# A change to a kernel

A Trainium2 kernel in Tile for eight cores. Each change is traced through the code before it is run; then its result is given, and at the end why.

## The reference

~~~python
import numpy as np
import jax
import jax.numpy as jnp
def _softmax(x, axis=-1):
    return jax.nn.softmax(x, axis=axis)
def _gelu(x):
    return jax.nn.gelu(x, approximate=True)
def _silu(x):
    return jax.nn.silu(x)
def _sigmoid(x):
    return jax.nn.sigmoid(x)
def _layernorm(x, axis=-1, eps=1e-5):
    m = jnp.mean(x, axis=axis, keepdims=True)
    v = jnp.var(x, axis=axis, keepdims=True)
    return (x - m) / jnp.sqrt(v + eps)
def _scatter_add(tgt, idx, src, axis=0):
    return tgt.at[idx].add(src)
def _segment_sum(src, seg, n):
    return jax.ops.segment_sum(src, seg, n)
kernel_name = 'mk_conv_seq_d1_conv_nhwc512_a6ee92'
def setup_float32(seed: int = 0):
    np.random.seed(seed)
    _w = jnp.asarray
    def _rec_inputs():
        import jax
        import jax.numpy as jnp
        _gk = jax.random.key(0)
        x = 7.22e-05 + 1 * jax.random.normal(jax.random.fold_in(_gk, 1), (16, 32, 32, 512), jnp.float32)
        return x
    x = _rec_inputs()
    def _L0_conv_setup():
        import jax, jax.numpy as jnp
        import numpy as np
        N_HEADS = 8
        D_HEAD = 64
        SCALE = D_HEAD ** (-0.5)
        key = jax.random.key(0)
        k1, k2, k3 = jax.random.split(key, 3)
        B, H, W, C = (16, 32, 32, 512)
        ft = jax.random.normal(k1, (B, H, W, C), dtype=jnp.float32)
        w_qkv = jax.random.normal(k2, (C, N_HEADS * D_HEAD * 3), dtype=jnp.float32) * C ** (-0.5)
        b_qkv = jnp.zeros((N_HEADS * D_HEAD * 3,), dtype=jnp.float32)
        w_out = jax.random.normal(k3, (N_HEADS * D_HEAD, C), dtype=jnp.float32) * (N_HEADS * D_HEAD) ** (-0.5)
        b_out = jnp.zeros((C,), dtype=jnp.float32)
        return {'ft': ft, 'w_qkv': w_qkv, 'b_qkv': b_qkv, 'w_out': w_out, 'b_out': b_out}
    _L0_conv_all = _L0_conv_setup()
    _L0_conv_in = {k: v for k, v in _L0_conv_all.items() if k in ('w_qkv', 'b_qkv', 'w_out', 'b_out', )}
    del _L0_conv_all
    return {
        "x": x,
        "L0_conv_w_qkv": _L0_conv_in["w_qkv"],
        "L0_conv_b_qkv": _L0_conv_in["b_qkv"],
        "L0_conv_w_out": _L0_conv_in["w_out"],
        "L0_conv_b_out": _L0_conv_in["b_out"],
    }
def reference_float32(x, L0_conv_w_qkv, L0_conv_b_qkv, L0_conv_w_out, L0_conv_b_out):
    import jax
    import jax.numpy as jnp
    def _L0_conv_ref(ft, w_qkv, b_qkv, w_out, b_out):
        import jax, jax.numpy as jnp
        import numpy as np
        N_HEADS = 8
        D_HEAD = 64
        SCALE = D_HEAD ** (-0.5)
        B, H, W, C = ft.shape
        N = H * W
        x = ft.reshape(B, N, C)
        qkv = x @ w_qkv + b_qkv
        qkv = qkv.reshape(B, N, N_HEADS, 3 * D_HEAD)
        q, k, v = jnp.split(qkv, 3, axis=-1)
        attn = jnp.einsum('bxhd,byhd->bxyh', q, k) * SCALE
        attn = jax.nn.softmax(attn, axis=2)
        res = jnp.einsum('bxyh,byhd->bxhd', attn, v)
        res = res.reshape(B, N, N_HEADS * D_HEAD)
        res = res @ w_out + b_out
        res = res + x
        return res.reshape(B, H, W, C)
    def _gn(v, G=32, eps=1e-5):
        B_, H_, W_, C_ = v.shape
        g = v.reshape(B_, H_, W_, G, C_ // G)
        m = jnp.mean(g, axis=(1, 2, 4), keepdims=True)
        s = jnp.var(g, axis=(1, 2, 4), keepdims=True)
        return ((g - m) / jnp.sqrt(s + eps)).reshape(v.shape)
    def _ln_c(v, eps=1e-6):
        m = jnp.mean(v, axis=-1, keepdims=True)
        s = jnp.var(v, axis=-1, keepdims=True)
        return (v - m) / jnp.sqrt(s + eps)
    def _ln_t(v, eps=1e-5):
        m = jnp.mean(v, axis=-1, keepdims=True)
        s = jnp.var(v, axis=-1, keepdims=True)
        return (v - m) / jnp.sqrt(s + eps)
    def _to_tokens(v):
        B_, H_, W_, C_ = v.shape
        return v.reshape(B_, H_ * W_, C_)
    def _from_tokens(t, like):
        return t.reshape(like.shape)
    x = _L0_conv_ref(x, L0_conv_w_qkv, L0_conv_b_qkv, L0_conv_w_out, L0_conv_b_out)
    return x
_drawn_inputs = setup_float32
def setup_float32(seed=0):
    import zlib
    import numpy as np
    out = dict(_drawn_inputs(seed))
    spreads = {'L0_conv_b_qkv': (0.0, 0.1), 'L0_conv_b_out': (0.0, 0.1)}
    factors = {}
    for name, (base, spread) in spreads.items():
        noise = np.random.default_rng([zlib.crc32(name.encode()), seed]).standard_normal(out[name].shape)
        drawn = base * np.exp(spread * noise) if base else spread * noise
        out[name] = jnp.asarray(drawn.astype(out[name].dtype))
    for name, factor in factors.items():
        out[name] = (out[name] * factor).astype(out[name].dtype)
    return out
def setup_inputs():
    return {k: jnp.asarray(v).astype(jnp.bfloat16) for k, v in setup_float32(0).items()}
def reference(**inputs):
    out = reference_float32(**{k: v.astype(jnp.float32) for k, v in inputs.items()})
    return jax.tree.map(lambda v: v.astype(jnp.bfloat16), out)
~~~

## The kernel

This version passes the check below.

~~~python
from concourse import mybir
from concourse.libnrt import PhysicalAddress, get_dma_mask_from_physical, logical_to_physical_core_id
from concourse.masks import make_identity
BF = mybir.dt.bfloat16
F32 = mybir.dt.float32
ALU = mybir.AluOpType
ACTF = mybir.ActivationFunctionType
ET = mybir.EngineType
NB = 2
NH = 8
NP = 4
D = 64
SCALE = D ** -0.5
RMIN, RMAX = 1e-30, 1e25
def input_shard_spec():
    return {"x": (("core_a", "core_b", "hbm"), None, None, None)}
def kernel(tc, ins, outs):
    nc = tc.nc
    x = ins["x"]
    wqkv, bqkv = ins["L0_conv_w_qkv"], ins["L0_conv_b_qkv"]
    wout, bout = ins["L0_conv_w_out"], ins["L0_conv_b_out"]
    out = outs[0]
    xv = x[:, :, :, :].rearrange("b h w c -> (b h w) c").rearrange("(t p) c -> p t c", p=128)
    ov = out[:, :, :, :].rearrange("b h w c -> (b h w) c").rearrange("(r t p) c -> r t p c", r=8, p=128)
    stages = [(2 * s, 2) for s in range(7)] + [(14, 1), (15, 1)]
    stage_of = {t0 + n - 1: s for s, (t0, n) in enumerate(stages)}
    wv = wqkv[:, :].rearrange("(cc p) n -> p cc n", p=128)
    wov = wout[:, :].rearrange("(cc p) n -> p cc n", p=128)
    HALF = (slice(0, 64), slice(64, 128))
    land2 = nc.dram_tensor("reland", [7, 16, 128, 512], BF)
    land = [nc.dram_tensor(f"land{s}", [7, n, 128, 512], BF) for s, (t0, n) in enumerate(stages)]
    with tc.sbuf_pool(name="const", bufs=1) as cst, tc.sbuf_pool(name="work", bufs=2) as wk, \
            tc.psum_pool(name="psum", bufs=1) as ps, \
            tc.collective(replica_groups=[list(range(8))],
                          shared_outs=[t[:, :, :, :] for t in land] + [land2[:, :, :, :], (flags := cst.tile([128, 8, 16], BF, name="flags"))[:]],
                          sems=len(stages) + 2) as coll:
        mm = nc.tensor.matmul
        xs = [[cst.tile([128, 4, 512], BF, name=f"x{b}{h}") for h in range(2)] for b in range(NB)]
        w = [cst.tile([128, 4, 384], BF, name=f"w{p}") for p in range(NP)]
        wo = cst.tile([128, 4, 512], BF, name="wo")
        brow4 = cst.tile([4, 384], BF, name="brow4")
        brow = cst.tile([4, 2, 128], BF, name="brow")
        bvrow = cst.tile([1, 8, 64], BF, name="bvrow")
        borow = cst.tile([1, 512], BF, name="borow")
        ident = cst.tile([128, 128], BF, name="ident")
        make_identity(nc, ident[:])
        def loadw(eng, p):
            eng.dma_start(out=w[p][:], in_=wv[:, :, 384 * p:384 * p + 384])
        for t2 in range(2):
            nc.sync.dma_start(out=xs[0][0][:, 2 * t2:2 * t2 + 2, :], in_=xv[:, 2 * t2:2 * t2 + 2, :])
        loadw(nc.scalar, 0)
        nc.scalar.dma_start(out=brow4[:], in_=bqkv[:].rearrange("(p n) -> p n", p=NP))
        nc.scalar.dma_start(out=bvrow[:], in_=bqkv[:].rearrange("(o h t d) -> t o h d", o=1, h=8, t=3)[2])
        nc.scalar.dma_start(out=borow[:], in_=bout[:].rearrange("(o n) -> o n", o=1))
        nc.sync.dma_start(out=xs[0][1][:], in_=xv[:, 4:8, :])
        for p in range(1, NP):
            loadw(nc.sync, p)
        for h in range(2):
            nc.sync.dma_start(out=xs[1][h][:], in_=xv[:, 8 + 4 * h:12 + 4 * h, :])
        nc.sync.dma_start(out=wo[:], in_=wov)
        warm = cst.tile([128, 640], BF, name="warm")
        nc.vector.memset(warm[:], 0.0)
        ones = cst.tile([1, 128], BF, name="ones")
        nc.vector.memset(ones[:], 1.0)
        bias = cst.tile([128, 2, 4], F32, name="bias")
        bvb = cst.tile([128, 512], F32, name="bvb")
        bob = cst.tile([128, 512], F32, name="bob")
        wqk = [cst.tile([128, 4, 2, 128], BF, name=f"wqk{p}") for p in range(NP)]
        xT = [[cst.tile([128, 4, 512], BF, name=f"xT{b}{h}", tag=f"xT{h}") for h in range(2)] for b in range(NB)]
        QT = [[[cst.tile([128, 512], BF, name=f"q{b}{p}{h}") for h in range(2)] for p in range(NP)] for b in range(NB)]
        KT = [[[cst.tile([128, 512], BF, name=f"k{b}{p}{h}") for h in range(2)] for p in range(NP)] for b in range(NB)]
        V = [[[cst.tile([128, 4, 2, D + 1], BF, name=f"v{b}{p}{h}") for h in range(2)] for p in range(NP)] for b in range(NB)]
        R = [[cst.tile([128, 2, 512], BF, name=f"r{b}{q}") for q in range(4)] for b in range(NB)]
        xb = [[cst.tile([128, 512], F32, name=f"xb{b}{t}") for t in range(8)] for b in range(NB)]
        rc = cst.tile([128, 36, 4], F32, name="rc")
        nc.vector.memset(rc[:], 1.0)
        onecol = cst.tile([128, 1], BF, name="onecol")
        nc.vector.memset(onecol[:], 1.0)
        for b in range(NB):
            for p in range(NP):
                for h in range(2):
                    nc.gpsimd.memset(V[b][p][h][:, :, :, D:D + 1], 1.0)
        TURN = 96
        turn = {"f": 0, "av": 0, "late": False}
        def bank(k, shape, dtype, name):
            return ps.tile(shape, dtype, name=name, tag=f"bank{k}", offset=2048 * k)
        def other(kind, shape, dtype, name):
            turn[kind] += 1
            if turn["late"]:
                return bank({"f": 7, "av": 6}[kind], shape, dtype, name)
            return bank({"f": 6, "av": 4}[kind] + turn[kind] % 2, shape, dtype, name)
        def score(slot, shape):
            return ps.tile(shape, F32, name="s", tag=f"s{slot}", offset=4096 * slot)
        def acc():
            return other("f", [128, 512], F32, "f")
        def accb():
            return other("f", [128, 1024], BF, "fb")
        def f_xT(b, h, t2, eng=None):
            a = accb()
            d = a[:].rearrange("p (c n) -> p c n", c=4)
            for t in range(2):
                for cc in range(4):
                    nc.tensor.transpose(d[:, cc, t * 128:t * 128 + 128], xs[b][h][:, 2 * t2 + t, cc * 128:cc * 128 + 128], ident[:])
            dst = xT[b][h][:, :, 256 * t2:256 * t2 + 256]
            if eng is nc.scalar:
                nc.scalar.copy(dst[:, 2:4], d[:, 2:4])
                nc.vector.tensor_copy(dst[:, 0:2], d[:, 0:2])
            else:
                nc.vector.tensor_copy(dst, d)
            yield
        def f_qk(b, p, kind, h):
            a = acc()
            for cc in range(4):
                mm(a[:], lhsT=wqk[p][:, cc, kind, :], rhs=xT[b][h][:, cc, :], start=cc == 0, stop=cc == 3)
                if cc == 1:
                    yield
            dst = (QT, KT)[kind][b][p][h][:]
            nc.vector.tensor_scalar_add(dst, a[:], bias[:, kind, p:p + 1])
            yield
        def f_v(b, p, h):
            a = acc()
            wsel = w[p][:].rearrange("p c (h t d) -> p c h t d", h=2, t=3)
            for t in range(4):
                for cc in range(4):
                    mm(a[:, t * 128:t * 128 + 128], lhsT=xT[b][h][:, cc, t * 128:t * 128 + 128], rhs=wsel[:, cc, :, 2, :],
                       start=t == 0 and cc == 0, stop=cc == 3, skip_group_check=True)
                if t == 1:
                    yield
            nc.vector.tensor_tensor(V[b][p][h][:, :, :, 0:D], a[:].rearrange("p (t h d) -> p t h d", t=4, h=2),
                                    bvb[:, 128 * p:128 * p + 128].rearrange("p (h d) -> p h d", h=2).unsqueeze(1).to_broadcast([128, 4, 2, D]), op=ALU.add)
            yield
        def run(gen):
            for _ in gen:
                pass
        RT = {}
        made = {}
        slot = [0]
        mine = {}
        lastrt = cst.tile([128, 4, 128], BF, name="lastrt")
        def f_rT(b, t0, n):
            a = accb()
            d = a[:, 0:512 * n].rearrange("p (t c n) -> p t c n", t=n, c=4)
            for t in range(n):
                for hc in range(4):
                    nc.tensor.transpose(d[:, t, hc, :], R[b][(t0 + t) // 2][:, (t0 + t) % 2, hc * 128:hc * 128 + 128], ident[:])
            rt = wk.tile([128, n, 4, 128], BF, name="rt", tag="rt", bufs=3, padded_shape=[128, 2, 4, 128])
            nc.vector.tensor_copy(rt[:], d)
            for t in range(n):
                RT[b, t0 + t] = rt[:, t]
                made[b, t0 + t] = slot[0]
            yield
        def f_out(b, t, redo=None):
            s = next(i for i, (t0, n) in enumerate(stages) if t0 <= 8 * b + t < t0 + n)
            t0, n = stages[s]
            j = 8 * b + t - t0
            if j == 0 and redo is None:
                mine[s] = wk.tile([128, n, 512], BF, name="mine", tag="mine", bufs=9, padded_shape=[128, 2, 512])
            a = acc()
            for hc in range(4):
                mm(a[:], lhsT=RT[b, t][:, hc, :], rhs=wo[:, hc, :], start=hc == 0, stop=hc == 3)
                if hc == 1:
                    yield
            nc.vector.tensor_tensor(mine[s][:, j, :] if redo is None else redo, a[:], xb[b][t][:], op=ALU.add)
            if j == n - 1 and redo is None:
                send(s)
            yield
        def last_T(p0, n):
            tr = bank(free, [128, n, 128], BF, "tr")
            for p in range(p0, p0 + n):
                nc.tensor.transpose(tr[:, p - p0, :], R[1][3][:, 1, p * 128:p * 128 + 128], ident[:])
            nc.vector.tensor_copy(lastrt[:, p0:p0 + n, :], tr[:])
            if p0 == 3:
                guard_send()
        def last_M(p0, n):
            if p0 == 0:
                mine[8] = wk.tile([128, 1, 512], BF, name="mine", tag="mine", bufs=9, padded_shape=[128, 2, 512])
                mine["acc"] = bank(free + 1, [128, 512], F32, "lastacc")
            for p in range(p0, p0 + n):
                mm(mine["acc"][:], lhsT=lastrt[:, p, :], rhs=wo[:, p, :], start=p == 0, stop=p == 3)
            if p0 == 3:
                nc.vector.tensor_tensor(mine[8][:, 0, :], mine["acc"][:], xb[1][7][:], op=ALU.add)
                send(8)
        def root_args(arm):
            root_phys = logical_to_physical_core_id(arm.logical - arm.logical % 8, arm.node_id_4)
            root = PhysicalAddress.from_phys(root_phys, node_id=arm.node_id_4)
            return dict(pid=root.pnc, routing_id=root.rid, dma_engine_mask=get_dma_mask_from_physical(arm.pa.phys, root_phys))
        def root_inc(arm):
            root_phys = logical_to_physical_core_id(arm.logical, arm.node_id_4)
            srcs = [logical_to_physical_core_id(arm.logical + r, arm.node_id_4) for r in range(1, 8)]
            return sum(bin(get_dma_mask_from_physical(src, root_phys)).count("1") for src in srcs)
        def send(s):
            t0, n = stages[s]
            for arm in tc.SwitchCoreId([ET.Pool, ET.SP], n=256):
                rank = arm.logical % 8
                if rank:
                    coll.remote_dma(land[s][rank - 1].rearrange("t p c -> p t c"), mine[s][:], remote_sem=coll.sems[s], **root_args(arm))
                else:
                    if s == 0:
                        coll.wait_entry_barrier(synchronizes=[t[:, :, :, :] for t in land])
                    nc.sync.dma_start(out=ov[0, t0:t0 + n].rearrange("t p c -> p t c"), in_=mine[s][:])
                    coll.wait_inc(coll.sems[s], root_inc(arm), acquire=[land[s][:, :, :, :]])
                    cuts = [0, 7] if s < 5 else [0, 2, 4, 7] if s < 8 else [0, 7]
                    for r0, r1 in zip(cuts, cuts[1:]):
                        nc.sync.dma_start(out=ov[1 + r0:1 + r1, t0:t0 + n].rearrange("r t (a p) c -> r t a (p c)", p=16),
                                          in_=land[s][r0:r1].rearrange("r t (a p) c -> r t a (p c)", p=16))
        def guard_fold():
            rcf = rc[:, 0:35, :].rearrange("p a b -> p (a b)")
            nc.vector.tensor_reduce(rc[:, 35, 2:3], rcf, axis=mybir.AxisListType.X, op=ALU.min)
            nc.vector.tensor_reduce(rc[:, 35, 3:4], rcf, axis=mybir.AxisListType.X, op=ALU.max)
        def guard_send():
            ok = cst.tile([128, 4], F32, name="ok")
            ok1 = cst.tile([128, 1], F32, name="ok1")
            myflag = cst.tile([128, 16], BF, name="myflag")
            nc.vector.tensor_single_scalar(ok[:], rc[:, 35, :], RMIN, op=ALU.is_ge)
            nc.vector.scalar_tensor_tensor(out=ok[:], in0=rc[:, 35, :], scalar=RMAX, in1=ok[:], op0=ALU.is_le, op1=ALU.mult)
            nc.vector.tensor_reduce(ok1[:], ok[:], axis=mybir.AxisListType.X, op=ALU.min)
            nc.vector.tensor_copy(myflag[:], ok1[:].to_broadcast([128, 16]))
            coll.remote_dma_broadcast_einops(flags[:], myflag[:], remote_sem=coll.sems[len(stages)], repeat="R p f -> S p R f")
        def guard_recv():
            coll.wait_inc(coll.sems[len(stages)], 16, acquire=[flags[:]])
            allok = cst.tile([128, 1], BF, name="allok")
            nc.vector.tensor_reduce(allok[:], flags[:].rearrange("p r f -> p (r f)"), axis=mybir.AxisListType.X, op=ALU.min)
            tot = other("av", [1, 1], F32, "tot")
            mm(tot[:], lhsT=allok[:], rhs=onecol[:], start=True, stop=True)
            toti = cst.tile([1, 1], mybir.dt.int32, name="toti")
            nc.vector.tensor_copy(toti[:], tot[:])
            return nc.values_load(toti[0:1, 0:1], min_val=0, max_val=128)
        def safe_path():
            for b in range(NB):
                for p in range(NP):
                    for h in range(2):
                        for t in range(8):
                            s = score(t % 2, [128, 1024])
                            for kh in range(2):
                                mm(s[:, 512 * kh:512 * kh + 512], lhsT=QT[b][p][t // 4][HALF[h], t % 4 * 128:t % 4 * 128 + 128],
                                   rhs=KT[b][p][kh][HALF[h], :], start=True, stop=True)
                            mx = wk.tile([128, 2], F32, name="mx", tag="mx")
                            nc.vector.tensor_reduce(mx[:, 0:1], s[:], axis=mybir.AxisListType.X, op=ALU.max)
                            nc.vector.tensor_single_scalar(mx[:, 1:2], mx[:, 0:1], -SCALE, op=ALU.mult)
                            pq = wk.tile([128, 1024], BF, name="pq", tag="P", bufs=5)
                            nc.scalar.activation(pq[:], s[:], ACTF.Exp, scale=SCALE, bias=mx[:, 1:2])
                            a = accb()
                            for kt in range(8):
                                nc.tensor.transpose(a[:, kt * 128:kt * 128 + 128], pq[:, kt * 128:kt * 128 + 128], ident[:])
                            pt = wk.tile([128, 1024], BF, name="pt", tag="P", bufs=5)
                            nc.vector.tensor_copy(pt[:], a[:])
                            o = other("av", [128, D + 1], F32, "o2")
                            for kt in range(8):
                                mm(o[:], lhsT=pt[:, kt * 128:kt * 128 + 128], rhs=V[b][p][kt // 4][:, kt % 4, h, :], start=kt == 0, stop=kt == 7)
                            r = wk.tile([128, 1], F32, name="r2", tag="r2")
                            nc.vector.reciprocal(r[:], o[:, D:D + 1])
                            c = (2 * p + h) * D
                            nc.vector.tensor_scalar_mul(R[b][t // 2][:, t % 2, c:c + D], o[:, 0:D], r[:])
                for t in range(0, 8, 2):
                    run(f_rT(b, t, 2))
                    for i in (t, t + 1):
                        run(f_out(b, i, xs[b][i // 4][:, i % 4, :]))
            for arm in tc.SwitchCoreId([ET.Pool, ET.SP], n=256):
                rank = arm.logical % 8
                sem = coll.sems[len(stages) + 1]
                for j in range(4):
                    src = xs[j // 2][j % 2]
                    if rank:
                        coll.remote_dma(land2[rank - 1, 4 * j:4 * j + 4].rearrange("t p c -> p t c"), src[:], remote_sem=sem, **root_args(arm))
                    else:
                        nc.sync.dma_start(out=ov[0, 4 * j:4 * j + 4].rearrange("t p c -> p t c"), in_=src[:])
                if rank == 0:
                    coll.wait_inc(sem, 4 * root_inc(arm), acquire=[land2[:, :, :, :]])
                    nc.sync.dma_start(out=ov[1:8], in_=land2[:, :, :, :])
        units = [(0, p, 2 * q, 2) for p in range(NP) for q in range(4)]
        units += [(1, p, 2 * q, 2) for q in range(3) for p in range(NP)]
        units += [(1, p, t, 1) for t in (6, 7) for p in range(NP)]
        steps = [(u, j) for u in range(len(units)) for j in range(2 * units[u][3])]
        free = 2 * ((len(steps) - TURN) % 3)
        P = {}
        AV = {}
        ready = {}
        def qk(i):
            u, j = steps[i]
            b, p, t0, n = units[u]
            nk = 4 // n
            s = score(i % 2 if i < TURN else (i - TURN) % 3, [128, 2, nk, 128 * n])
            for k in range(nk):
                kt = nk * j + k
                for h in range(2):
                    mm(s[:, h, k, :], lhsT=KT[b][p][kt // 4][HALF[h], kt % 4 * 128:kt % 4 * 128 + 128],
                       rhs=QT[b][p][t0 // 4][HALF[h], t0 % 4 * 128:t0 % 4 * 128 + 128 * n], start=True, stop=True, skip_group_check=True)
            P[i] = wk.tile([128, 2, nk, 128 * n], BF, name="P", tag="P", bufs=5)
            nc.scalar.activation(P[i][:].rearrange("p a b c -> p (a b c)"), s[:].rearrange("p a b c -> p (a b c)"), ACTF.Exp, scale=SCALE)
        def av(i, g):
            u, j = steps[i]
            b, p, t0, n = units[u]
            nk = 4 // n
            if j == 0:
                AV[u] = other("av", [128, n, 2, D + 1], F32, "av")
            a = AV[u]
            pt = P.pop(i)
            for k in range(nk):
                kt = nk * j + k
                for t in range(n):
                    for h in range(2):
                        mm(a[:, t, h, :], lhsT=pt[:, h, k, t * 128:t * 128 + 128], rhs=V[b][p][kt // 4][:, kt % 4, h, :],
                           start=kt == 0 and t == 0 and h == 0, stop=kt == 7, skip_group_check=True)
            if kt == 7:
                r = rc[:, u, 0:2 * n].rearrange("p (t h) -> p t h", t=n)
                nc.vector.reciprocal(r, a[:, :, :, D])
                nc.vector.tensor_tensor(R[b][t0 // 2][:, t0 % 2:t0 % 2 + n].rearrange("p t (h d) -> p t h d", h=8)[:, :, 2 * p:2 * p + 2, :], a[:, :, :, 0:D],
                                        r.unsqueeze(3).to_broadcast([128, n, 2, D]), op=ALU.mult)
                if p == 3:
                    ready[b, t0] = g
        fill = []
        credit = 0.0
        def add(dl, cost, fn, *a, rel=None):
            gen = fn(*a)
            n = 2 if cost == 1 else 1
            for k in range(n):
                fill.append((dl, min(cost, .5), gen, rel, a[:2] if fn is f_out else None, k < n - 1))
        begun = []
        def fillers(g, want, most=99):
            nonlocal credit
            slot[0] += 1
            j = 0
            while j < len(fill) and most:
                dl, cost, gen, rel, src, more = fill[j]
                if begun and gen not in begun or \
                        rel is not None and (rel not in ready or g <= ready[rel]) or src is not None and made.get(src, slot[0]) == slot[0]:
                    j += 1
                    continue
                if not want(fill[j]):
                    break
                fill.pop(j)
                next(gen)
                credit -= cost
                most -= 1
                begun[:] = [gen] if more else []
                if most < 90 and not more:
                    break
                j = 0
        def pair(b, p, c0):
            add(c0 - 1, 1, f_qk, b, p, 0, 0)
            add(c0 - 1, 1, f_qk, b, p, 1, 0)
            add(c0, 1, f_qk, b, p, 1, 1)
            add(c0, 1, f_v, b, p, 0)
            add(c0 + 1, 1, f_v, b, p, 1)
        pair(0, 0, 0)
        del fill[0:4]
        add(3, 1, f_qk, 0, 0, 0, 1)
        for p in range(1, 4):
            pair(0, p, 8 * p)
            add(8 * p + 3, 1, f_qk, 0, p, 0, 1)
        for h in range(2):
            for c2 in range(2):
                add(29, .5, f_xT, 1, h, c2)
        for p in range(4):
            pair(1, p, 32 + 2 * p)
        for p in range(4):
            add((45, 45, 50, 52)[p], 1, f_qk, 1, p, 0, 1)
        for b, t0, n, dl in [(0, 0, 2, 32), (0, 2, 2, 35), (0, 4, 2, 38), (0, 6, 2, 41), (1, 0, 2, 45), (1, 2, 2, 52), (1, 4, 2, 59), (1, 6, 1, 62)]:
            add(dl, .25 * n, f_rT, b, t0, n, rel=(b, t0))
            for t in range(n):
                add(dl, 1, f_out, b, t0 + t, rel=(b, t0))
        fill.sort(key=lambda f: f[0])
        with tc.manual_schedule(engines={ET.PE, ET.Activation, ET.DVE}):
            wm = bank(4, [128, 512], F32, "wm")
            for _ in range(6):
                mm(wm[:], lhsT=warm[:, 0:128], rhs=warm[:, 128:640], start=True, stop=True)
            run(f_xT(0, 0, 0))
            nc.vector.tensor_copy(wqk[0][:].rearrange("p c t (h d) -> p c t h d", h=2), w[0][:].rearrange("p c (h t d) -> p c t h d", h=2, t=3)[:, :, 0:2])
            nc.vector.tensor_copy(brow[:].rearrange("p t (h d) -> p t h d", h=2), brow4[:].rearrange("p (h t d) -> p t h d", h=2, t=3)[:, 0:2])
            run(f_xT(0, 0, 1, nc.scalar))
            bp = bank(0, [128, 2, 4], BF, "bp")
            for t in range(2):
                nc.tensor.transpose(bp[:, t, :], brow[:, t, :], ident[0:4, 0:4])
            nc.vector.tensor_copy(bias[:], bp[:])
            half = [[bank(k, [128, 256], F32, "half") for k in ks] for ks in ((4, 5), (2, 3))]
            def half_mm(c):
                for kind in range(2):
                    for cc in range(4):
                        mm(half[c][kind][:], lhsT=wqk[0][:, cc, kind, :], rhs=xT[0][0][:, cc, 256 * c:256 * c + 256], start=cc == 0, stop=cc == 3)
            def half_out(c):
                cols = slice(256 * c, 256 * c + 256)
                nc.vector.tensor_scalar_add(QT[0][0][0][:, cols], half[c][0][:], bias[:, 0, 0:1])
                nc.scalar.activation(KT[0][0][0][:, cols], half[c][1][:], ACTF.Identity, bias=bias[:, 1, 0:1])
            half_mm(0)
            half_out(0)
            half_mm(1)
            run(f_xT(0, 1, 0))
            qk(0)
            half_out(1)
            run(f_xT(0, 1, 1))
            for row, dst in ((bvrow[:].rearrange("o h d -> o (h d)"), bvb), (borow[:], bob)):
                bb = other("av", [128, 512], F32, "bb")
                mm(bb[:], lhsT=ones[:], rhs=row, start=True, stop=True)
                nc.vector.tensor_copy(dst[:], bb[:])
            for b in range(NB):
                for t in range(8):
                    nc.gpsimd.tensor_tensor(xb[b][t][:], xs[b][t // 4][:, t % 4, :], bob[:], op=ALU.add)
            NC = len(steps) // 2
            for g in range(NC + 1):
                for i in (2 * g, 2 * g + 1):
                    if g < NC and i:
                        qk(i)
                rate = tot = 0.0
                for dl, cost, *_r in fill:
                    tot += cost
                    if dl < 900:
                        rate = max(rate, tot / max(1, dl - g + 1))
                credit = min(credit + rate, 1.0 if g > 46 else 2.0)
                if not turn["late"]:
                    fillers(g, lambda f: f[0] <= g)
                else:
                    fillers(g, lambda f: f[3] and not f[4] and f[0] <= g + 3)
                if g == NC:
                    last_T(2, 1)
                    last_M(0, 2)
                for i in (2 * g - 2, 2 * g - 1):
                    if i >= 0:
                        av(i, g)
                    if i == len(steps) - 2:
                        last_M(2, 1)
                if g < 3:
                    for p in (g + 1,):
                        nc.vector.tensor_copy(wqk[p][:].rearrange("p c t (h d) -> p c t h d", h=2), w[p][:].rearrange("p c (h t d) -> p c t h d", h=2, t=3)[:, :, 0:2])
                if turn["late"]:
                    fillers(g, lambda f: credit >= .5 or f[0] < g or f[0] >= 58, 2)
                else:
                    fillers(g, lambda f: credit >= .5)
                if 2 * g == TURN:
                    fillers(g, lambda f: begun)
                    turn["late"] = True
                if g == NC - 1:
                    last_T(0, 2)
                    guard_fold()
            last_T(3, 1)
            last_M(3, 1)
        with tc.If(guard_recv() < 128):
            safe_path()
~~~

## The check

Each version is built for the chip and then run in the instruction-level simulator with its race detector on. The run must end, and the outputs must be finite and agree with the reference within bounds. A version can fail by a data race, a semaphore race, a deadlock, NaN or inf, wrong values, a read of memory that it has not written, or a refusal by the build. The simulator fills memory that was never written with NaN and refuses most reads of bytes that still belong to an earlier tile. Tile gives a tile its slot at its first write; tiles of one tag take their slots in the order in which the code first writes them, while other ready work may be reordered; a deadlock over slots is found when the kernel is built. The race detector takes semaphore waits and drains, with what follows from them, as order. Queue order serves between TensorE's matmuls and transposes, except in the row-tile case below; on another engine it does not order a compute instruction's write after an earlier compute instruction's read, whatever the distance. It also counts as data races, when nothing orders them, two engines on one PSUM bank and 32-partition quadrant, reads included; two matmuls from different row tiles of one tiling mode into one bank and quadrant; and two Pool instructions in which different Q7 cores both read or both write the same 16 partitions, the cores being counted from each operand's start partition. A wait on an engine's compute instruction covers its earlier compute instructions. Most reads of SBUF or PSUM bytes last written under another tensor's name are refused, padding included.

## Change 1, to the kernel above

~~~diff
--- before.py
+++ after.py
@@ -286,7 +286,7 @@
                     mm(s[:, h, k, :], lhsT=KT[b][p][kt // 4][HALF[h], kt % 4 * 128:kt % 4 * 128 + 128],
                        rhs=QT[b][p][t0 // 4][HALF[h], t0 % 4 * 128:t0 % 4 * 128 + 128 * n], start=True, stop=True, skip_group_check=True)
             P[i] = wk.tile([128, 2, nk, 128 * n], BF, name="P", tag="P", bufs=5)
-            nc.scalar.activation(P[i][:].rearrange("p a b c -> p (a b c)"), s[:].rearrange("p a b c -> p (a b c)"), ACTF.Exp, scale=SCALE)
+            nc.scalar.activation(P[i][:].rearrange("p a b c -> p (a b c)"), s[:].rearrange("p a b c -> p (a b c)"), ACTF.Exp, scale=SCALE * 40)
         def av(i, g):
             u, j = steps[i]
             b, p, t0, n = units[u]
~~~

### Trace

1. The diff has one hunk. In `qk`, the `scale` immediate of the Exp activation goes from `SCALE` to `SCALE * 40`, which is 0.125 × 40 = 5.0. It touches the values in `P[i]` (tag "P", bufs 5) and whatever they feed. No shape, bank, semaphore, tag or index changes.

2. Legality and order. Does an immediate of 5.0 need anything new? The Trainium skill says ACTIVATE computes `func(scale * in + bias)` with scale as an immediate or pointer, so 5.0 is as legal as 0.125. The operands are unchanged, so the main loop keeps its order and waits. Closed.

3. Size of the scores. `x` is about unit normal and `w_qkv` is normal times 512^-0.5, so q and k entries have a spread near 1. A 64-term dot product spreads by about 8. Before, logits had spread near 1 and exp stayed small. Now the exponent has spread near 40. fp32 and bf16 overflow above about 88.7, which is 2.2 spreads. About 1.3 percent of scores exceed that, some 13 of each row's 1024 keys, and the row maximum is near 130.

4. First trip, `qk(0)`: u=0, b=0, p=0, t0=0, n=2, nk=2, so `s` is [128, 2, 2, 256]. With 512 query/head rows and 256 keys each, there are 131072 scores, and over a thousand of them go past 88.7. The skill's account gives exp a high-saturation result for large input, so `P[0]` holds inf from the first activation.

5. Through `av`: the `V` column `D` is 1.0, so the denominator sums positive terms and becomes +inf, not NaN. The other columns of `V` carry both signs, so inf and -inf meet in one sum and give NaN. `nc.vector.reciprocal(r, ...)` gives 0 in `rc`, and `R` gets NaN from NaN × 0 or inf × 0. A middle trip (u=10) and the last (u=35, n=1) behave alike, since every unit has the same spread.

6. Does the fast result stay as the output? `f_rT`, `f_out`, `last_M` and `send` carry NaN into `mine`, `land` and `ov`. `guard_fold` takes the minimum over `rc[:, 0:35, :]`, which is 0, while column 35 slots 0 and 1 hold the last unit. `is_ge` RMIN = 1e-30 fails, so `ok1` is 0 and `myflag` is 0. The broadcast puts it in `flags` on all eight cores, `allok` has zeros, and `guard_recv() < 128` holds everywhere. The guard trips without reading a NaN.

7. Is `safe_path` sound? Its own lines use `scale=SCALE` with `bias=mx[:, 1:2]`, untouched by the diff, and it recomputes from `QT`, `KT` and `V`, which are finite. Its `reciprocal` reads a sum of at least about 1. Every column of `R` is rewritten for all p, h and t before `f_rT` reads it. `f_out` with `redo` writes `xs`, whose earlier value is already in `xb`.

8. Collection there: `sem` is `coll.sems[10]`, unused elsewhere. Each of seven ranks sends four transfers of 4 tiles into `land2`, and the root waits for `4 * root_inc(arm)`. Then `ov[1:8]` is written whole, with `ov[0]` written in four parts. So `ov` would end finite and near the reference, and wrong final values are not supported.

9. The question left is whether non-finite numbers met on the way count. The check lists "NaN or inf" among the failures beside wrong values, and the simulator marks unwritten memory by NaN, which a finiteness test on instruction data would serve. Step 4 puts inf in `P[0]` on every schedule, and step 5 puts NaN in `R` long before the guard. The printed lines do not show whether intermediate values are tested or only the final output.

10. Weighing. No race, deadlock, space or stale read follows from the hunk. What is certain is inf from the first Exp and NaN in the fast path's output stores. If only the final output is examined, the guarded recompute saves the version. If values are examined on the way, it stops at the first activation. The forecast is a stop over inf or NaN, with a pass through `safe_path` as the real alternative.

Verdict before the run: it produces NaN or inf (chance of passing: 39 in 100).

### Result

The version produced NaN or inf.

~~~text
concourse.bass_interp.WorkerFailure: Worker process crashed during simulation: 1 (exit code 1), 2 (exit code 1), 3 (exit code 1), 4 (exit code 1), 5 (exit code 1), 6 (exit code 1), 7 (exit code 1), 8 (exit code 1)
Worker 1 raised bass_rust.NonfiniteError: dt.float32@s_314_set:[[1024, 128], [1, 1024]]_acted has 1815 nonfinite elements, 1.384735107421875%
(The other workers' errors are in this exception's `raised`, and on stderr.)
~~~

## Why change 1 failed

Another version passed the same check. Against the failing version:

~~~diff
--- before.py
+++ after.py
@@ -11,7 +11,7 @@
 NP = 4
 D = 64
 SCALE = D ** -0.5
-RMIN, RMAX = 1e-30, 1e25
+RMIN, RMAX = 1.0, 1e25
 def input_shard_spec():
     return {"x": (("core_a", "core_b", "hbm"), None, None, None)}
 def kernel(tc, ins, outs):
@@ -286,7 +286,7 @@
                     mm(s[:, h, k, :], lhsT=KT[b][p][kt // 4][HALF[h], kt % 4 * 128:kt % 4 * 128 + 128],
                        rhs=QT[b][p][t0 // 4][HALF[h], t0 % 4 * 128:t0 % 4 * 128 + 128 * n], start=True, stop=True, skip_group_check=True)
             P[i] = wk.tile([128, 2, nk, 128 * n], BF, name="P", tag="P", bufs=5)
-            nc.scalar.activation(P[i][:].rearrange("p a b c -> p (a b c)"), s[:].rearrange("p a b c -> p (a b c)"), ACTF.Exp, scale=SCALE * 40)
+            nc.scalar.activation(P[i][:].rearrange("p a b c -> p (a b c)"), s[:].rearrange("p a b c -> p (a b c)"), ACTF.Exp, scale=SCALE)
         def av(i, g):
             u, j = steps[i]
             b, p, t0, n = units[u]
~~~

The edit alone causes it. In `qk` the exponent factor becomes `SCALE * 40` = 0.125 × 40 = 5. A score sums 64 products of near unit-normal q and k, so its spread is about 8 and the exponent's about 40. fp32 exp overflows near 88.7, about 2.2 spreads, which leaves roughly 1.3 percent of elements above it. The message agrees: `s_314_set`, 128 partitions by 1024, is 131072 elements, and 1815 of them are 1.3847 percent. The name and shape fit a score tile in `qk`, likely an early one. The simulator stops at the activation's fp32 result, before any guard line.

The deciding rule comes from the message (`NonfiniteError`): an activation's result that is not finite fails, although the kernel was built to discard it. The restored `scale=SCALE` keeps exponents near unit spread, so it cures the overflow itself. The other line that differs, `RMIN` = 1.0, plays no part in the cure: the kernel above passes with 1e-30. It only makes the guard trip always, because a sum of 1024 exponentials of unit spread exceeds 1 and its reciprocal is below 1.0, so the version that passed took `safe_path()`.

The code covers the case at run time (read from the code; not run with infinite denominators): an infinite or huge denominator makes its reciprocal in `rc` fall below `RMIN` = 1e-30, `ok` becomes 0, `guard_recv() < 128` holds, and `safe_path()` recomputes with the row maximum subtracted and rewrites `ov`.

On a chip the printed code would recompute the output, so only the checker objects.

The trace in hindsight. The forecast was right. Step 3 decided it: spread 40 against 88.7 gives about 1.3 percent, and the message's 1815 of 131072 matches, as does step 4's "over a thousand". Step 4 rested partly on a guess: the Trainium skill mentions high saturation for large inputs and gives exp's result for +Inf, but does not print the value for a large finite input; the simulator's report supplies it. The result settles step 9's doubt, whether intermediate values are tested: they are, at the activation. Steps 6 to 8, on the guard and `safe_path`, describe code that this run never reached. Their counts hold: `coll.sems[10]` is `len(stages) + 1` with nine stages, and each of seven ranks sends four transfers.

To carry over. When a change enlarges the scale of an unshifted Exp, compute the exponent's spread against 88.7 and treat an overflow as a failure at that activation, even where a later guard would throw the value away.
